# A change to a kernel

A Trainium2 kernel in Tile for eight cores. Each change is traced through the code before it is run; then its result is given, and at the end why.

## The inputs

The reference program's inputs, by name, type and shape, before any split over the cores:

~~~text
L0_attn_a_x: bfloat16 [2, 2048, 256]
L0_attn_a_w_qkv: bfloat16 [256, 768]
L0_attn_a_w_out: bfloat16 [256, 256]
L0_attn_a_pos_bias: bfloat16 [44, 16]
L0_attn_a_scale_embed: bfloat16 [44, 16]
L0_attn_a_if_gain: bfloat16 [16]
L0_attn_b_Wqkv: bfloat16 [256, 768]
L0_attn_b_Wo: bfloat16 [256, 256]
L0_ffn_W1: bfloat16 [8, 1024, 256]
L0_ffn_b1: bfloat16 [8, 1024]
L0_ffn_W2: bfloat16 [8, 256, 1024]
L0_ffn_b2: bfloat16 [8, 256]
~~~

## The kernel

This version passes the check below.

~~~python
import numpy as np
import ml_dtypes
import concourse.bass as bass
from concourse import mybir
BF = mybir.dt.bfloat16
F32 = mybir.dt.float32
AF = mybir.ActivationFunctionType
ALU = mybir.AluOpType
GROUP = [list(range(8))]
DIAG = [128, 96, 384]
EPS = 1e-5
def input_shard_spec():
    w = ("core_a", "core_b", "hbm")
    return {
        "L0_ffn_W1": (w, None, None),
        "L0_ffn_b1": (w, None),
        "L0_ffn_W2": (w, None, None),
        "L0_ffn_b2": (w, None),
    }
def _consts():
    p = np.arange(128)
    c = {}
    c["ident"] = np.eye(128)
    c["hmask"] = (p[:, None] // 16 == np.arange(8)[None, :]).astype(float)
    c["pmask"] = ((p[:, None] // 16) % 2 == np.arange(2)[None, :]).astype(float)
    gs = np.zeros((128, 128))
    gm = np.zeros((128, 2))
    for h in range(16):
        gs[h, p // 16 == h % 8] = 1.0
        gm[h, h // 8] = 1.0
    c["gsel"] = gs
    c["gmask"] = gm
    return c
def _rope():
    inv = 1.0 / 10000.0 ** (np.arange(0, 16, 2, dtype=np.float32) / 16)
    fr = np.outer(np.arange(2048, dtype=np.float32), inv)
    emb = np.concatenate([fr, fr], -1)
    e = np.arange(128) % 16
    tab = np.stack([np.cos(emb).T[e], np.sin(emb).T[e]], 1)
    return tab.reshape(128, 2, 4, 512).transpose(2, 0, 1, 3)
def kernel(tc, ins, outs):
    nc = tc.nc
    bf = ml_dtypes.bfloat16
    cdict = _consts()
    offs, n = {}, 0
    for k, v in cdict.items():
        offs[k] = (n, n + v.shape[1])
        n += v.shape[1]
    cb_dram = nc.inline_tensor(np.concatenate(list(cdict.values()), 1).astype(bf), name="cbf")
    rope_dram = nc.inline_tensor(_rope().astype(bf), name="crope")
    fl = np.ones((8, 128, 2), np.float32)
    for r in (0, 4):
        fl[r, :, 0] = 0.0
        fl[r, :96, 1] = 0.0
    flag_dram = nc.inline_tensor(fl, name="cflag")
    x_d = ins["L0_attn_a_x"].rearrange("b t c -> (b t) c")
    out_d = outs[0].rearrange("b t c -> (b t) c")
    pid = nc.sync.partition_id()
    pidv = nc.vector.partition_id()
    with tc.sbuf_pool(name="per", bufs=1) as per, tc.sbuf_pool(name="wk", bufs=2) as wk, \
            tc.psum_pool(name="psm", bufs=1) as psm, \
            tc.tile_pool(name="dr", bufs=1, space=bass.MemoryType.DRAM) as dr:
        cnt = [0]
        state = {"mm": [6, 7, 0, 1, 2, 3], "i": 0}
        def bank(b, shape, dt=F32):
            cnt[0] += 1
            return psm.tile(shape, dt, name=f"ps{cnt[0]}", offset=2048 * b)
        def mm(shape, dt=F32):
            l = state["mm"]
            state["i"] += 1
            return bank(l[state["i"] % len(l)], shape, dt)
        def AP(t, dims):
            return bass.AP(tensor=t.tensor, offset=t.offset, ap=[list(t.ap[0])] + dims)
        xb = per.tile([128, 7, 256], BF, name="xb")
        hs = nc.s_assert_within((pid * 512 + 3712) & 4095, 0, 3712,
                                skip_runtime_bounds_check_because="a multiple of 512 plus 128, modulo 4096, is at most 3712")
        nc.sync.dma_start(out=xb[:, 0:3, :], in_=x_d[bass.ds(hs, 384), :].rearrange("(n p) c -> p n c", p=128))
        x_own = x_d[bass.ds(pid * 512, 512), :].rearrange("(n p) c -> p n c", p=128)
        nc.sync.dma_start(out=xb[:, 3:4, :], in_=x_own[:, 0:1, :])
        nc.sync.dma_start(out=xb[:, 4:7, :], in_=x_own[:, 1:4, :])
        flg = per.tile([128, 2], F32, name="flg")
        nc.sync.dma_start(out=flg[:], in_=flag_dram[bass.ds(pid, 1), :, :].rearrange("o p c -> (o p) c"))
        cb = per.tile([128, n], BF, name="cb")
        nc.scalar.dma_start(out=cb[:], in_=cb_dram[:, :])
        wa = per.tile([128, 2, 768], BF, name="wa")
        nc.scalar.dma_start(out=wa[:], in_=ins["L0_attn_a_w_qkv"].rearrange("(k p) n -> p k n", p=128))
        sem_in = per.tile([44, 16], BF, name="sem_in")
        nc.scalar.dma_start(out=sem_in[:], in_=ins["L0_attn_a_scale_embed"][:, :])
        pbr = per.tile([1, 704], BF, name="pbr")
        nc.scalar.dma_start(out=pbr[:], in_=ins["L0_attn_a_pos_bias"].rearrange("(o a) b -> o (a b)", o=1))
        gain = per.tile([16, 1], BF, name="gain")
        nc.scalar.dma_start(out=gain[:], in_=ins["L0_attn_a_if_gain"].rearrange("(a b) -> a b", b=1))
        z = wk.tile([128, 2688], BF, name="Ph")
        nc.gpsimd.memset(z[:], 0.0)
        Dm = [dr.tile([128, 2688], BF, name=f"Dm{i}") for i in range(4)]
        Dh = dr.tile([40, 1280], BF, name="Dh")
        nc.sync.dma_start(out=Dh[:, :], in_=z[0:40, 0:1280])
        nc.sync.dma_start(out=Dm[0][:, :], in_=z[:])
        w1 = per.tile([128, 8, 256], BF, name="w1")
        nc.scalar.dma_start(out=w1[:], in_=ins["L0_ffn_W1"].rearrange("g (k p) n -> p (g k) n", p=128))
        w2 = per.tile([128, 2, 1024], BF, name="w2")
        nc.scalar.dma_start(out=w2[:], in_=ins["L0_ffn_W2"].rearrange("g (k p) n -> p (g k) n", p=128))
        wo_raw = per.tile([128, 2, 256], BF, name="wo_raw")
        nc.scalar.dma_start(out=wo_raw[:], in_=ins["L0_attn_a_w_out"].rearrange("(k p) n -> p k n", p=128))
        b1n = per.tile([8, 128], BF, name="b1n")
        nc.sync.dma_start(out=b1n[:], in_=ins["L0_ffn_b1"].rearrange("g (k p) -> (g k) p", p=128))
        b2 = per.tile([1, 256], BF, name="b2")
        nc.sync.dma_start(out=b2[:], in_=ins["L0_ffn_b2"][:, :])
        wbq = per.tile([128, 2, 768], BF, name="wbq")
        nc.scalar.dma_start(out=wbq[:], in_=ins["L0_attn_b_Wqkv"].rearrange("(k p) n -> p k n", p=128))
        tabs = per.tile([128, 2, 512], BF, name="tabs")
        nc.sync.dma_start(out=tabs[:], in_=rope_dram[bass.ds(pid & 3, 1), :, :, :].rearrange("o p s t -> (o p) s t"))
        for i in range(1, 4):
            nc.sync.dma_start(out=Dm[i][:, :], in_=z[:])
        wob = per.tile([128, 2, 256], BF, name="wob")
        nc.scalar.dma_start(out=wob[:], in_=ins["L0_attn_b_Wo"].rearrange("(k p) n -> p k n", p=128))
        def C(k):
            return cb[:, offs[k][0]:offs[k][1]]
        ident = C("ident")
        nhalf = per.tile([128, 8], F32, name="nhalf")
        nc.vector.memset(nhalf[:], -0.5)
        ones1 = per.tile([1, 128], BF, name="ones1")
        nc.vector.memset(ones1[:], 1.0)
        zrow = per.tile([1, 272], BF, name="zrow")
        nc.vector.memset(zrow[:], 0.0)
        kT = per.tile([128, 2, 896], BF, name="kT")
        qe = per.tile([128, 2, 600], BF, name="qe")
        qo = per.tile([128, 2, 600], BF, name="qo")
        for t_ in (qe, qo):
            nc.vector.memset(t_[:, :, 0:40], 0.0)
            nc.vector.memset(t_[:, :, 548:600], 0.0)
        V = per.tile([128, 12, 16, 17], BF, name="V")
        nc.gpsimd.memset(V[:, :, :, 16:17], 1.0)
        pmf = per.tile([128, 2], F32, name="pmf")
        nc.gpsimd.tensor_copy(pmf[:], C("pmask"))
        x1 = per.tile([128, 4, 256], F32, name="x1")
        x2 = per.tile([128, 4, 256], F32, name="x2")
        M = per.tile([128, 2, 256], BF, name="M")
        bM = per.tile([1, 256], BF, name="bM")
        woa = per.tile([128, 2, 256], BF, name="woa")
        def ln_stats(xs, nb, nm):
            st = wk.tile([128, nb, 6], F32, name="st" + nm)
            mv = wk.tile([128, nb, 2], F32, name="mv" + nm)
            for b in range(nb):
                nc.vector.bn_stats(st[:, b, :], xs(b))
            for b in range(nb):
                nc.vector.bn_aggr(mv[:, b, :], st[:, b, :])
            ve = wk.tile([128, nb], F32, name="ve" + nm)
            nc.vector.tensor_scalar(ve[:], mv[:, :, 1], EPS, None, op0=ALU.add)
            rs = wk.tile([128, nb], F32, name="rs" + nm)
            nc.gpsimd.tensor_tensor(rs[:], ve[:], nhalf[:, 0:nb], op=ALU.pow)
            return mv, rs
        def norm_T(x, mv, rs, b, dst, nm, act, bk=None):
            xn = wk.tile([128, 256], BF, name="xn" + nm)
            nc.vector.tensor_scalar(xn[:], x, mv[:, b, 0:1], rs[:, b:b + 1], op0=ALU.subtract, op1=ALU.mult)
            tp = mm([128, 2, 128], BF) if bk is None else bank(bk, [128, 2, 128], BF)
            for k in range(2):
                nc.tensor.transpose(tp[:, k, :], xn[:, 128 * k:128 * k + 128], ident)
            (nc.scalar.copy if act else nc.vector.tensor_copy)(dst, tp[:])
        def ffn_blk(x, dst, nm, bk, act):
            mv, rs = ln_stats(lambda b: x, 1, nm)
            xT_ = wk.tile([128, 2, 128], BF, name="fT" + nm)
            norm_T(x, mv, rs, 0, xT_[:], nm, act, bk)
            ps = bank(bk, [128, 256])
            nc.tensor.matmul(ps[:], lhsT=ones1[:], rhs=bM[:], start=True, stop=False)
            for k in range(2):
                nc.tensor.matmul(ps[:], lhsT=xT_[:, k, :], rhs=M[:, k, :], start=False, stop=(k == 1))
            nc.vector.tensor_tensor(dst, ps[:], x, op=ALU.add)
        def attn_out(src, wo, xres, xdst, nm, bk, act):
            rec = wk.tile([128, 16], F32, name="rec" + nm)
            nc.vector.reciprocal(rec[:], src[:, :, 16])
            at = wk.tile([128, 16, 16], BF, name="at" + nm)
            nc.vector.tensor_tensor(at[:], src[:, :, 0:16], AP(rec[:], [[1, 16], [0, 16]]), op=ALU.mult)
            tp = bank(bk, [128, 2, 128], BF)
            for k in range(2):
                nc.tensor.transpose(tp[:, k, :], at[:, 8 * k:8 * k + 8, :].rearrange("p a b -> p (a b)"), ident)
            aT = wk.tile([128, 2, 128], BF, name="aT" + nm)
            (nc.scalar.copy if act else nc.vector.tensor_copy)(aT[:], tp[:])
            ps = bank(bk, [128, 256])
            for k in range(2):
                nc.tensor.matmul(ps[:], lhsT=aT[:, k, :], rhs=wo[:, k, :], start=(k == 0), stop=(k == 1))
            nc.vector.tensor_tensor(xdst, ps[:], xres, op=ALU.add)
        xT = per.tile([128, 2, 896], BF, name="xT")
        def qproj(a, b):
            for ct in range(2):
                ps = mm([128, 512])
                for k in range(2):
                    nc.tensor.matmul(ps[:, 0:b - a], lhsT=wa[:, k, 128 * ct:128 * ct + 128], rhs=xT[:, k, 384 + a:384 + b], start=(k == 0), stop=(k == 1))
                nc.vector.tensor_copy(qe[:, ct, 40 + a:40 + b], ps[:, 0:b - a])
                nc.scalar.copy(qo[:, ct, 39 + a:39 + b], ps[:, 0:b - a])
        def kproj(a, b):
            for ct in range(2):
                ps = mm([128, 512])
                for k in range(2):
                    nc.tensor.matmul(ps[:, 0:b - a], lhsT=wa[:, k, 256 + 128 * ct:384 + 128 * ct], rhs=xT[:, k, a:b], start=(k == 0), stop=(k == 1))
                nc.scalar.copy(kT[:, ct, a:b], ps[:, 0:b - a])
        def vproj(b):
            a, nt = (128 * b, 128) if b < 7 else ((384 - 96 + 128 * (b - 7), 128) if b < 11 else (344, 40))
            ps = mm([128, 256])
            for k in range(2):
                nc.tensor.matmul(ps[0:nt, :], lhsT=xT[:, k, a:a + nt], rhs=wa[:, k, 512:768], start=(k == 0), stop=(k == 1))
            src = ps[0:nt, :].rearrange("p (h d) -> p h d", d=16)
            if b in (0, 1, 2, 7, 11):
                f = 1 if b == 7 else 0
                nc.scalar.activation(V[0:nt, b, :, 0:16], src, AF.Copy, scale=flg[0:nt, f:f + 1])
            else:
                nc.scalar.copy(V[0:nt, b, :, 0:16], src)
        mvA, rsA = ln_stats(lambda b: xb[:, b, :], 4, "a")
        for b in (3, 2, 1, 0):
            norm_T(xb[:, b, :], mvA, rsA, b, xT[:, :, 128 * b:128 * b + 128], "a", act=True)
        sprep = per.tile([44, 8, 16], BF, name="sprep")
        nc.gpsimd.tensor_copy(sprep[:], AP(sem_in[:], [[0, 8], [1, 16]]))
        seps = mm([128, 64])
        nc.tensor.matmul(seps[:, 0:44], lhsT=sprep[:].rearrange("p a b -> p (a b)"), rhs=ident[0:44, 0:44], start=True, stop=True)
        sew = per.tile([128, 44], F32, name="sew")
        nc.vector.tensor_scalar(sew[:], seps[:, 0:44], 1.0, 0.25, op0=ALU.add, op1=ALU.mult)
        wse = per.tile([128, 44, 8], BF, name="wse")
        nc.gpsimd.tensor_tensor(wse[:], AP(C("hmask"), [[0, 44], [1, 8]]), AP(sew[:], [[1, 44], [0, 8]]), op=ALU.mult)
        for b in (0, 1, 2, 7, 11):
            f = 1 if b == 7 else 0
            nc.gpsimd.tensor_scalar(V[:, b, :, 16], V[:, b, :, 16], flg[:, f:f + 1], None, op0=ALU.mult)
        mvH, rsH = ln_stats(lambda b: xb[:, 4 + b, :], 3, "h")
        for b in range(3):
            norm_T(xb[:, 4 + b, :], mvH, rsH, b, xT[:, :, 512 + 128 * b:640 + 128 * b], "h", act=(b != 0))
        kproj(256, 640)
        qproj(0, 256)
        kproj(0, 256)
        def prep_ffn():
            w2T = wk.tile([128, 8, 256], BF, name="w2T", bufs=1)
            for o8 in range(8):
                tp = mm([128, 2, 128], BF)
                for k in range(2):
                    nc.tensor.transpose(tp[:, k, :], w2[:, k, 128 * o8:128 * o8 + 128], ident)
                nc.scalar.copy(w2T[:, o8, :].rearrange("p (a b) -> p a b", a=2), tp[:])
            b1p = mm([128, 8], BF)
            nc.tensor.transpose(b1p[:], b1n[:], ident[0:8, 0:8])
            b1T = per.tile([128, 8], BF, name="b1T")
            nc.scalar.copy(b1T[:], b1p[:])
            for k in range(2):
                ps = mm([128, 256])
                for o8 in range(8):
                    nc.tensor.matmul(ps[:], lhsT=w1[:, o8, 128 * k:128 * k + 128], rhs=w2T[:, o8, :], start=(o8 == 0), stop=(o8 == 7))
                nc.scalar.copy(M[:, k, :], ps[:])
            ps = mm([1, 256])
            for o8 in range(8):
                nc.tensor.matmul(ps[:], lhsT=b1T[:, o8:o8 + 1], rhs=w2T[:, o8, :], start=(o8 == 0), stop=False)
            nc.tensor.matmul(ps[:], lhsT=ident[0:1, 0:1], rhs=b2[:], start=False, stop=True)
            nc.scalar.copy(bM[:], ps[:])
            grhs = per.tile([16, 2], BF, name="grhs")
            gf = per.tile([16, 1], F32, name="gf")
            nc.gpsimd.tensor_copy(gf[:], gain[:])
            nc.gpsimd.tensor_scalar(grhs[:], C("gmask")[0:16, :], gf[:, 0:1], None, op0=ALU.mult)
            gps = mm([128, 2])
            nc.tensor.matmul(gps[:], lhsT=C("gsel")[0:16, :], rhs=grhs[:], start=True, stop=True)
            gv = per.tile([128, 2], F32, name="gv")
            nc.scalar.copy(gv[:], gps[:])
            for k in range(2):
                nc.scalar.activation(woa[:, k, :], wo_raw[:, k, :], AF.Copy, scale=gv[:, k:k + 1])
        wrot = per.tile([128, 2, 2, 16, 16], BF, name="wrot")
        def prep_wrot():
            for k in range(2):
                src = wbq[:, k, 0:512].rearrange("p (w h d) -> p w h d", d=16, w=2)
                nc.gpsimd.tensor_scalar(wrot[:, k, :, :, 0:8], src[:, :, :, 8:16], -1.0, None, op0=ALU.mult)
                nc.gpsimd.tensor_copy(wrot[:, k, :, :, 8:16], src[:, :, :, 0:8])
        Phs = {}
        Phh = per.tile([40, 80, 16], BF, name="Phh")
        def scores_a(prod, lo, nt, pt, halo):
            for hf, (s0, s1) in enumerate(((0, 32), (32, 44))):
                sc = bank(4 + hf, [128, 512])
                w = 16 * (s1 - s0)
                nc.tensor.matmul(sc[0:nt, 0:w], lhsT=ones1[:, 0:nt], rhs=pbr[:, 16 * s0:16 * s1], start=True, stop=False, skip_group_check=True)
                order = list(range(s0, min(s1, 41), 2)) + list(range(s0 + 1, min(s1, 41), 2)) + list(range(max(s0, 41), s1))
                if halo:
                    order = [sl for sl in order if sl < 41]
                for ct in range(2):
                    for sl in order:
                        c0 = 16 * (sl - s0) + 8 * ct
                        nc.tensor.matmul(sc[0:nt, c0:c0 + 8], lhsT=prod[ct][:, sl, lo:lo + nt], rhs=wse[:, sl, :],
                                         start=False, stop=(ct == 1 and sl == order[-1]), skip_group_check=True)
                nc.scalar.activation(pt[0:nt, 16 * s0:16 * s1], sc[0:nt, 0:w], AF.Exp)
        def skew(dram, pitch, pt, nt, hold):
            sk = bass.AP(tensor=dram.tensor, offset=dram.offset, ap=[[pitch + 16, nt], [1, 656]])
            nc.sync.dma_start(out=sk, in_=pt[0:nt, 0:656])
            nc.sync.dma_start(out=hold[:].rearrange("p t h -> p (t h)"), in_=dram)
        def block_a1(i):
            n0 = 168 if i == 0 else 128
            s_lo = -40 if i == 0 else 128 * i
            prod = [wk.tile([128, 44, 168], BF, name="prod", bufs=3) for _ in range(2)]
            d = n0 - 128
            for ct in range(2):
                for par in range(2):
                    ns = 21 - par
                    qs = (qe, qo)[par][:, ct, s_lo + 40:s_lo + 40 + n0]
                    kk = kT[:, ct, 384 + s_lo:384 + s_lo + n0]
                    pieces = [(nc.vector, 0, 10), (nc.vector, 10, ns)]
                    if ct == 1 and par == 1:
                        pieces = [(nc.vector, 0, 10), (nc.gpsimd, 10, 15), (nc.gpsimd, 15, 20)]
                    for (eng, j0, j1) in pieces:
                        eng.tensor_tensor(prod[ct][:, par + 2 * j0:par + 2 * j1 - 1:2, 0:n0],
                                          bass.AP(tensor=qs.tensor, offset=qs.offset + 2 * j0, ap=[list(qs.ap[0]), [2, j1 - j0], [1, n0]]),
                                          AP(kk, [[0, j1 - j0], [1, n0]]), op=ALU.mult)
                kd = kT[:, ct, 384 + 128 * i - 128:384 + 128 * i]
                qd = qe[:, ct, 40 + 128 * i:168 + 128 * i]
                nc.gpsimd.tensor_tensor(prod[ct][:, 41:43, d:n0], AP(qd, [[0, 2], [1, 128]]), AP(kd, [[32, 2], [1, 128]]), op=ALU.mult)
                nc.gpsimd.tensor_tensor(prod[ct][:, 43, d:n0], qd, kT[:, ct, 128 * i:128 + 128 * i], op=ALU.mult)
            if i == 0:
                pth = wk.tile([40, 704], BF, name="pth")
                scores_a(prod, 0, 40, pth, True)
                skew(Dh[:, :], 1280, pth, 40, Phh)
            pt = wk.tile([128, 704], BF, name="pt")
            scores_a(prod, d, 128, pt, False)
            Phs[i] = wk.tile([128, 168, 16], BF, name="Ph")
            skew(Dm[i][:, :], 2688, pt, 128, Phs[i])
            Wd = wk.tile([128, 3, 16, 17], BF, name="Wd")
            for di in range(3):
                vb = {0: 2, 1: 7, 2: 0}[di] + i
                pp_ = pt[:, 656 + 16 * di:672 + 16 * di]
                nc.gpsimd.tensor_tensor(Wd[:, di], V[:, vb], AP(pp_, [[1, 16], [0, 17]]), op=ALU.mult)
            return Wd
        xg = per.tile([128, 4, 2, 128], BF, name="xg")
        def block_a2(i, Wd):
            bk = 6 + i % 2
            act = i == 0
            o = bank(bk, [128, 16, 17])
            of = o[:].rearrange("p h e -> p (h e)")
            for di in range(3):
                nc.tensor.matmul(of, lhsT=ident, rhs=Wd[:, di].rearrange("p h e -> p (h e)"), start=(di == 0), stop=False, skip_group_check=True)
            for h in range(16):
                if i == 0:
                    nc.tensor.matmul(o[0:40, h, :], lhsT=Phh[:, 40:80, h], rhs=V[0:40, 11, h, :], start=False, stop=False, skip_group_check=True)
                else:
                    nc.tensor.matmul(o[0:40, h, :], lhsT=Phs[i - 1][:, 128:168, h], rhs=V[:, 2 + i, h, :], start=False, stop=False, skip_group_check=True)
            for h in range(16):
                nc.tensor.matmul(o[:, h, :], lhsT=Phs[i][:, 0:128, h], rhs=V[:, 3 + i, h, :], start=False, stop=(h == 15), skip_group_check=True)
            attn_out(o, woa, xb[:, 3 + i, :], x1[:, i, :], "A", bk, act)
            ffn_blk(x1[:, i, :], x2[:, i, :], "f", bk, act)
            mv, rs = ln_stats(lambda b: x2[:, i, :], 1, "g")
            norm_T(x2[:, i, :], mv, rs, 0, xg[:, i], "g", act, bk)
        QM = per.tile([128, 4, 2, 2, 128], BF, name="QM")
        KT = [per.tile([128, 4, 2, 128], BF, name=f"KT{c}") for c in range(4)]
        VB = [per.tile([128, 4, 16, 17], BF, name=f"VB{c}") for c in range(4)]
        for c in range(4):
            nc.gpsimd.memset(VB[c][:, :, :, 16:17], 1.0)
        acc = [per.tile([128, 16, 17], F32, name=f"acc{q}") for q in range(4)]
        accd = set()
        def gather(dst, src):
            with tc.collective(replica_groups=GROUP, shared_outs=[dst[:]], sems=1) as cc:
                (recv,) = cc.sems
                cc.remote_dma_broadcast_einops(dst[:], src, remote_sem=recv, repeat="R p f -> S p R f")
                cc.wait_inc(recv, 16, acquire=[dst[:]])
        def rope(c, w, bk, dst):
            ps = bank(bk, [128, 2, 2, 128])
            for ct in range(2):
                for k in range(2):
                    o_ = 256 * w + 128 * ct
                    nc.tensor.matmul(ps[:, 0, ct, :], lhsT=wbq[:, k, o_:o_ + 128], rhs=xg[:, c, k, :], start=(k == 0), stop=(k == 1))
                for k in range(2):
                    nc.tensor.matmul(ps[:, 1, ct, :], lhsT=wrot[:, k, w, 8 * ct:8 * ct + 8, :].rearrange("p a b -> p (a b)"),
                                     rhs=xg[:, c, k, :], start=(k == 0), stop=(k == 1))
            m_ = wk.tile([128, 2, 2, 128], BF, name="ropem")
            for s in range(2):
                nc.vector.tensor_tensor(m_[:, s], ps[:, s], AP(tabs[:, s, 128 * c:128 * c + 128], [[0, 2], [1, 128]]), op=ALU.mult)
            nc.vector.tensor_tensor(dst, m_[:, 0], m_[:, 1], op=ALU.add)
        def qkv_b(c):
            b0 = 6 + c % 2
            bs = [b0, 0, 1] if c == 0 else [b0, b0, b0]
            kv = wk.tile([128, 512], BF, name="kv")
            rope(c, 1, bs[0], kv[:, 0:256].rearrange("p (a b) -> p a b", a=2))
            ps = bank(bs[1], [128, 256])
            for k in range(2):
                nc.tensor.matmul(ps[:], lhsT=xg[:, c, k, :], rhs=wbq[:, k, 512:768], start=(k == 0), stop=(k == 1))
            (nc.scalar.copy if c == 0 else nc.vector.tensor_copy)(kv[:, 256:512], ps[:])
            every = wk.tile([128, 8, 512], BF, name="every")
            gather(every, kv[:])
            qr = wk.tile([128, 2, 128], BF, name="qr")
            rope(c, 0, bs[2], qr[:])
            for par in range(2):
                nc.vector.tensor_scalar(QM[:, c, :, par, :], qr[:], pmf[:, par:par + 1], None, op0=ALU.mult)
            base = nc.s_assert_within(pidv & 4, 0, 4, skip_runtime_bounds_check_because="only bit 2 is kept")
            nc.vector.tensor_copy(KT[c][:].rearrange("p s a t -> p s (a t)"), every[:, bass.ds(base, 4), 0:256])
            nc.vector.tensor_copy(VB[c][:, :, :, 0:16], every[:, bass.ds(base, 4), 256:512].rearrange("p s (h d) -> p s h d", d=16))
        stn = [0]
        def bpass(q, ks):
            O = bank(4, [128, 16, 17])
            nc.tensor.matmul(O[:].rearrange("p h e -> p (h e)"), lhsT=ones1[:], rhs=zrow[:], start=True, stop=False, skip_group_check=True)
            tiles = [(c, ct, gp, sp) for c in ks for ct in range(2) for gp in range(2) for sp in range(2)]
            pend = []
            def flush(c, ct, gp, sp, pt, last):
                for u in range(2):
                    for s in range(2):
                        for par in range(2):
                            h = 8 * ct + 2 * (2 * gp + u) + par
                            nc.tensor.matmul(O[:, h, :], lhsT=pt[:, u, s, par, :], rhs=VB[c][:, 2 * sp + s, h, :],
                                             start=False, stop=(last and u + s + par == 3), skip_group_check=True)
            for (c, ct, gp, sp) in tiles:
                st = bank(2 * (stn[0] % 2), [128, 2, 2, 2, 128])
                stn[0] += 1
                for s in range(2):
                    for u in range(2):
                        p0 = 32 * (2 * gp + u)
                        nc.tensor.matmul(st[:, u, s], lhsT=KT[c][p0:p0 + 32, 2 * sp + s, ct, :],
                                         rhs=QM[p0:p0 + 32, q, ct], start=True, stop=True)
                pt = wk.tile([128, 2, 2, 2, 128], BF, name="pb", bufs=3)
                nc.scalar.activation(pt[:], st[:], AF.Exp, scale=0.25)
                pend.append((c, ct, gp, sp, pt))
                if len(pend) > 1:
                    flush(*pend.pop(0), False)
            flush(*pend.pop(0), True)
            if q in accd:
                nc.vector.tensor_tensor(acc[q][:], O[:], acc[q][:], op=ALU.add)
            else:
                nc.vector.tensor_copy(acc[q][:], O[:])
                accd.add(q)
        def tail(q):
            bk = 6 + q % 2
            x3 = wk.tile([128, 256], F32, name="x3")
            attn_out(acc[q], wob, x2[:, q, :], x3[:], "B", bk, q == 3)
            fin = wk.tile([128, 256], BF, name="fin")
            ffn_blk(x3[:], fin[:], "t", bk, q == 3)
            ev = wk.tile([128, 8, 256], BF, name="ev")
            gather(ev, fin[:])
            nc.sync.dma_start(out=out_d[:, :].rearrange("(r i p) c -> i p r c", r=8, p=128)[q], in_=ev[:])
        for b in (11, 3, 2, 7, 0):
            vproj(b)
        wds = {}
        wds[0] = block_a1(0)
        prep_ffn()
        kproj(640, 896)
        qproj(256, 512)
        for b in (4, 8, 1, 5, 9, 6, 10):
            vproj(b)
        prep_wrot()
        block_a2(0, wds[0])
        qkv_b(0)
        for i in range(1, 4):
            wds[i] = block_a1(i)
            block_a2(i, wds[i])
            qkv_b(i)
        bpass(0, [0])
        bpass(0, [1])
        bpass(1, [0, 1])
        bpass(0, [2])
        bpass(1, [2])
        bpass(2, [0, 1, 2])
        bpass(0, [3])
        tail(0)
        bpass(1, [3])
        tail(1)
        bpass(2, [3])
        tail(2)
        bpass(3, [0, 1, 2, 3])
        tail(3)
~~~

## The check

Each version is built for the chip and then run in the instruction-level simulator with its race detector on. The run must end, and the outputs must be finite and agree with the reference within bounds. A version can fail by a data race, a semaphore race, a deadlock, NaN or inf, wrong values, a read of memory that it has not written, or a refusal by the build. The simulator fills memory that was never written with NaN and refuses most reads of bytes that still belong to an earlier tile. Tile gives a tile its slot at its first write; tiles of one tag take their slots in the order in which the code first writes them, while other ready work may be reordered; a deadlock over slots is found when the kernel is built.

## Change 1, to the kernel above

~~~diff
--- before.py
+++ after.py
@@ -61,7 +61,7 @@
             tc.psum_pool(name="psm", bufs=1) as psm, \
             tc.tile_pool(name="dr", bufs=1, space=bass.MemoryType.DRAM) as dr:
         cnt = [0]
-        state = {"mm": [6, 7, 0, 1, 2, 3], "i": 0}
+        state = {"mm": [6, 7, 0, 1], "i": 0}
         def bank(b, shape, dt=F32):
             cnt[0] += 1
             return psm.tile(shape, dt, name=f"ps{cnt[0]}", offset=2048 * b)
@@ -264,20 +264,24 @@
                 nc.gpsimd.tensor_copy(wrot[:, k, :, :, 8:16], src[:, :, :, 0:8])
         Phs = {}
         Phh = per.tile([40, 80, 16], BF, name="Phh")
-        def scores_a(prod, lo, nt, pt, halo):
-            for hf, (s0, s1) in enumerate(((0, 32), (32, 44))):
-                sc = bank(4 + hf, [128, 512])
-                w = 16 * (s1 - s0)
-                nc.tensor.matmul(sc[0:nt, 0:w], lhsT=ones1[:, 0:nt], rhs=pbr[:, 16 * s0:16 * s1], start=True, stop=False, skip_group_check=True)
-                order = list(range(s0, min(s1, 41), 2)) + list(range(s0 + 1, min(s1, 41), 2)) + list(range(max(s0, 41), s1))
-                if halo:
-                    order = [sl for sl in order if sl < 41]
-                for ct in range(2):
+        def scores_a(jobs):
+            scs = []
+            for (prod, lo, nt, pt, halo, b0) in jobs:
+                sc = [bank(b0 + hf, [128, 512]) for hf in range(2)]
+                for hf, (s0, s1) in enumerate(((0, 32), (32, 44))):
+                    nc.tensor.matmul(sc[hf][0:nt, 0:16 * (s1 - s0)], lhsT=ones1[:, 0:nt], rhs=pbr[:, 16 * s0:16 * s1], start=True, stop=False, skip_group_check=True)
+                scs.append(sc)
+            for ct in range(2):
+                for (prod, lo, nt, pt, halo, b0), sc in zip(jobs, scs):
+                    order = list(range(0, 41, 2)) + list(range(1, 41, 2)) + ([] if halo else [41, 42, 43])
                     for sl in order:
-                        c0 = 16 * (sl - s0) + 8 * ct
-                        nc.tensor.matmul(sc[0:nt, c0:c0 + 8], lhsT=prod[ct][:, sl, lo:lo + nt], rhs=wse[:, sl, :],
-                                         start=False, stop=(ct == 1 and sl == order[-1]), skip_group_check=True)
-                nc.scalar.activation(pt[0:nt, 16 * s0:16 * s1], sc[0:nt, 0:w], AF.Exp)
+                        hf = sl // 32
+                        c0 = 16 * (sl - 32 * hf) + 8 * ct
+                        nc.tensor.matmul(sc[hf][0:nt, c0:c0 + 8], lhsT=prod[ct][:, sl, lo:lo + nt], rhs=wse[:, sl, :],
+                                         start=False, stop=(ct == 1 and sl == (31, order[-1])[hf]), skip_group_check=True)
+                    if ct == 1:
+                        nc.scalar.activation(pt[0:nt, 0:512], sc[0][0:nt, :], AF.Exp)
+                        nc.scalar.activation(pt[0:nt, 512:704], sc[1][0:nt, 0:192], AF.Exp)
         def skew(dram, pitch, pt, nt, hold):
             sk = bass.AP(tensor=dram.tensor, offset=dram.offset, ap=[[pitch + 16, nt], [1, 656]])
             nc.sync.dma_start(out=sk, in_=pt[0:nt, 0:656])
@@ -294,7 +298,7 @@
                     kk = kT[:, ct, 384 + s_lo:384 + s_lo + n0]
                     pieces = [(nc.vector, 0, 10), (nc.vector, 10, ns)]
                     if ct == 1 and par == 1:
-                        pieces = [(nc.vector, 0, 10), (nc.gpsimd, 10, 15), (nc.gpsimd, 15, 20)]
+                        pieces = [(nc.vector, 0, 10), (nc.vector, 10, 15), (nc.gpsimd, 15, 20)] if i == 0 else [(nc.vector, 0, 10), (nc.gpsimd, 10, 15), (nc.gpsimd, 15, 20)]
                     for (eng, j0, j1) in pieces:
                         eng.tensor_tensor(prod[ct][:, par + 2 * j0:par + 2 * j1 - 1:2, 0:n0],
                                           bass.AP(tensor=qs.tensor, offset=qs.offset + 2 * j0, ap=[list(qs.ap[0]), [2, j1 - j0], [1, n0]]),
@@ -303,22 +307,24 @@
                 qd = qe[:, ct, 40 + 128 * i:168 + 128 * i]
                 nc.gpsimd.tensor_tensor(prod[ct][:, 41:43, d:n0], AP(qd, [[0, 2], [1, 128]]), AP(kd, [[32, 2], [1, 128]]), op=ALU.mult)
                 nc.gpsimd.tensor_tensor(prod[ct][:, 43, d:n0], qd, kT[:, ct, 128 * i:128 + 128 * i], op=ALU.mult)
+            pt = wk.tile([128, 704], BF, name="pt")
+            jobs = [(prod, d, 128, pt, False, 4)]
             if i == 0:
                 pth = wk.tile([40, 704], BF, name="pth")
-                scores_a(prod, 0, 40, pth, True)
+                jobs.insert(0, (prod, 0, 40, pth, True, 2))
+            scores_a(jobs)
+            if i == 0:
                 skew(Dh[:, :], 1280, pth, 40, Phh)
-            pt = wk.tile([128, 704], BF, name="pt")
-            scores_a(prod, d, 128, pt, False)
             Phs[i] = wk.tile([128, 168, 16], BF, name="Ph")
             skew(Dm[i][:, :], 2688, pt, 128, Phs[i])
+            return pt
+        xg = per.tile([128, 4, 2, 128], BF, name="xg")
+        def block_a2(i, pt):
             Wd = wk.tile([128, 3, 16, 17], BF, name="Wd")
             for di in range(3):
                 vb = {0: 2, 1: 7, 2: 0}[di] + i
                 pp_ = pt[:, 656 + 16 * di:672 + 16 * di]
                 nc.gpsimd.tensor_tensor(Wd[:, di], V[:, vb], AP(pp_, [[1, 16], [0, 17]]), op=ALU.mult)
-            return Wd
-        xg = per.tile([128, 4, 2, 128], BF, name="xg")
-        def block_a2(i, Wd):
             bk = 6 + i % 2
             act = i == 0
             o = bank(bk, [128, 16, 17])
@@ -420,13 +426,13 @@
             ev = wk.tile([128, 8, 256], BF, name="ev")
             gather(ev, fin[:])
             nc.sync.dma_start(out=out_d[:, :].rearrange("(r i p) c -> i p r c", r=8, p=128)[q], in_=ev[:])
+        wds = {}
+        wds[0] = block_a1(0)
+        kproj(640, 896)
+        qproj(256, 512)
         for b in (11, 3, 2, 7, 0):
             vproj(b)
-        wds = {}
-        wds[0] = block_a1(0)
         prep_ffn()
-        kproj(640, 896)
-        qproj(256, 512)
         for b in (4, 8, 1, 5, 9, 6, 10):
             vproj(b)
         prep_wrot()
~~~

### Trace

1. The diff in order.
 - `state["mm"]` drops banks 2 and 3, so the rotation is 6, 7, 0, 1.
 - `scores_a` takes a list of jobs, each with a first bank `b0`. It opens two banks per job, runs `ct` outermost, and picks the bank by `sl // 32`.
 - In `block_a1(0)`, for `ct == 1 and par == 1`, one product piece (10 to 15) moves from GpSimd to Vector.
 - `pt` is created before `pth`, both jobs go into one `scores_a`, and the halo uses banks 2 and 3. `block_a1` returns `pt`.
 - The `Wd` products move from `block_a1` to the start of `block_a2`.
 - `block_a1(0)`, `kproj(640, 896)` and `qproj(256, 512)` now precede the first `vproj` loop and `prep_ffn`.

2. Bank rotation. `state["i"]` is incremented before use, so the first `mm` tile is in bank 7, then 0, 1, 6, 7. Each helper evacuates its tile before its next `mm` request, so a tile waiting for its bank waits only on earlier code. The explicit users of 6, 7, 0 and 1 are `block_a2`, `qkv_b`, `tail` and the score tiles of `bpass`; all shared these banks before. Each tile is at most 2048 bytes ([128, 512] fp32). Fewer banks mean more waiting and no cycle.

3. Who holds banks 2 and 3? `jobs.insert(0, (prod, 0, 40, pth, True, 2))` gives the halo tiles these two. No `mm` tile lies there now, and `bpass` writes `bank(2 * (stn[0] % 2), ...)`, which covers banks 0-1 or 2-3, long after both halo activations. The main job has banks 4 and 5, next used by `block_a1(1)`, and bank 4 later by `O`. Four distinct banks are open in `scores_a(jobs)`, and their first writes are the four bias matmuls in code order, so no tile in the set waits for another.

4. Accumulation bits. Could one group's start wipe another's partial sums? The Trainium skill's page on PSUM says a `first_mm` matmul clears the bits of the 2 KiB bank it writes, on the quadrants written. The starts write bank 2 (columns 0:512), bank 3 (0:192), bank 4 (0:512) and bank 5 (0:192), once each, before any product matmul. For the halo, nt = 40 touches quadrants 0 and 1, and every later halo matmul writes the same 40 partitions. Each product matmul adds 8 columns onto bias with bits set. Interleaved matmuls from elsewhere go to other banks, so the four groups are independent.

5. Column and bank indices, by hand. `order` is 0, 2, ..., 40, then 1, 3, ..., 39, then 41, 42, 43 for the main job. Slot 0: bank 0 of the pair, c0 = 0 for ct 0 and 8 for ct 1. Slot 30: c0 = 480. Slot 32: `hf = 1`, c0 = 0. Slot 40: c0 = 128. Slot 43, ct 1: c0 = 184, ending at 192. The old columns were `16 * (sl - s0) + 8 * ct` with s0 = 0 or 32, which are the same values.

6. Stop flags. The test is `sl == (31, order[-1])[hf]`. In the first bank the last slot issued is 31, since the even ones up to 30 come earlier. In the second bank it is 43, or 39 for the halo. Both are the last writes to their banks, and both activations follow all matmuls of that job.

7. Are unwritten PSUM columns read? The halo skips slots 41 to 43, but `sc[1][0:nt, 0:192]` was filled by the bias matmul there, so columns 144:192 are finite. `skew` takes only `pt[0:nt, 0:656]` anyway. For the main job all 44 slots are written. While the halo activation reads banks 2 and 3, PE proceeds in 4 and 5: no shared bank.

8. The moved product piece. For par = 1, j0 = 10, j1 = 15 the destination slice is `21:30:2`, slots 21, 23, 25, 27, 29: five. The source starts 20 columns in, with dims [2, 5], [1, 168]. The next piece writes 31 to 39 and the first writes 1 to 19, so odd slots 1 to 39 are all covered. Both SBUF inputs start at partition 0, so the quadrant warning of the Trainium skill's page on VectorE is not met; all operands are SBUF bf16. For i = 1 to 3 the old split stands.

9. Inputs of the earlier `block_a1(0)`. It reads `qe` columns 0 to 207 (base 0, offset up to 40, width 168) and `qo` up to 205. The memset covers 0:40 and `qproj(0, 256)` covers 40:296 of `qe` and 39:295 of `qo`. `kT` is read at 344:512, 256:416 and 0:128, all written by `kproj(256, 640)` and `kproj(0, 256)`. `wse` and `pbr` are written earlier. Nothing from the delayed `vproj` is needed, since the V reader moved.

10. The moved `Wd`. In `block_a2(0, wds[0])` the argument is `pt`. It reads `V[:, 2]`, `V[:, 7]`, `V[:, 0]`, written by the first `vproj` loop; that loop now runs after `block_a1(0)` but before `block_a2(0)`. For i = 1 it reads blocks 3, 8 and 1, and for i = 3, blocks 5, 10 and 3, all projected before. The column-16 scaling by `flg` also comes earlier. GpSimd operands are all SBUF, and `Wd` is written before its identity matmuls.

11. Slot lives. Tag `pt` has two slots: `pt` of block 0 takes one and is read until `block_a2(0)`; block 1 takes the other; block 2 needs the first after `block_a2(0)` has finished, which the code places earlier. `prod` has three: block 0 uses two, block 1 the third and then the first once block 0's ct 0 matmuls end. Does the new `ct` outermost order hold slots in a loop? Those matmuls depend only on block 0's own products, so it does not. `Wd` has two slots, one per block, consumed in the same function. `Ph` order stays z, Phs[0], Phs[1], Phs[2], Phs[3]; Phs[0] is last read in `block_a2(1)`, before Phs[2] is written.

12. DRAM skew. The order remains zero fill, skewed store, read back, on tracked tiles; the halo ends at 39 * 1296 + 656 = 51200 = 40 * 1280 elements, exactly inside. `skew(Dh...)` now follows both jobs, and its source `pth` was written in full by both halo activations.

13. Other reordering. `kproj(640, 896)` writes `kT` 640:896 and `qproj(256, 512)` writes `qe` 296:552; `block_a1(0)` reads neither range. `prep_ffn` still precedes `block_a2(0)`, which needs `woa`, `M` and `bM`. No tile grows, so space is unchanged, and the collectives are not altered.

14. Weighing. The riskiest new access is four accumulation groups open at once, with the halo in banks 2 and 3; it is closed by the distinct `b0` values and the mm list without 2 and 3. The delayed V reader is closed by the `vproj` loops ahead of `block_a2(0)`. No fault was found, so the forecast is that the version passes.

Verdict before the run: it passes the check (chance of passing: 92 in 100).

### Result

The version passed the check.

## Why change 1 passed

A near version read memory that it had not written, or went out of bounds:

~~~text
concourse.bass_interp.WorkerFailure: Worker process crashed during simulation: 1 (exit code 1), 2 (exit code 1), 3 (exit code 1), 4 (exit code 1), 5 (exit code 1), 6 (exit code 1), 7 (exit code 1), 8 (exit code 1)
Worker 1 raised RuntimeError: Attempt to read data for sbuf tensor V_166 (id: 28) accessed memory that's partially uninitialized
(The other workers' errors are in this exception's `raised`, and on stderr.)
~~~

From that version to this one:

~~~diff
--- before.py
+++ after.py
@@ -318,4 +318,7 @@
             Phs[i] = wk.tile([128, 168, 16], BF, name="Ph")
             skew(Dm[i][:, :], 2688, pt, 128, Phs[i])
+            return pt
+        xg = per.tile([128, 4, 2, 128], BF, name="xg")
+        def block_a2(i, pt):
             Wd = wk.tile([128, 3, 16, 17], BF, name="Wd")
             for di in range(3):
@@ -323,7 +326,4 @@
                 pp_ = pt[:, 656 + 16 * di:672 + 16 * di]
                 nc.gpsimd.tensor_tensor(Wd[:, di], V[:, vb], AP(pp_, [[1, 16], [0, 17]]), op=ALU.mult)
-            return Wd
-        xg = per.tile([128, 4, 2, 128], BF, name="xg")
-        def block_a2(i, Wd):
             bk = 6 + i % 2
             act = i == 0
~~~

The delicate point is `V`. The change moves `wds[0] = block_a1(0)` ahead of `for b in (11, 3, 2, 7, 0):` with `vproj(b)`. Before the change that loop came first, so the `Wd` products could stand in `block_a1`. At the new call only `nc.gpsimd.memset(V[:, :, :, 16:17], 1.0)` and the `flg` scaling of column 16 have touched `V`; columns 0 to 15 are unwritten.

The near version still computed `Wd` inside `block_a1`. For i = 0 it therefore read `V[:, vb]` for blocks 2, 7 and 0 before their projection. Its message, "V_166 ... partially uninitialized", fits a block of which one column in 17 is written. The message does not name the instruction; the likely one is the GpSimd product at di = 0. Only the place of that code differs between the versions: here `block_a1` ends with `return pt`, and `block_a2(i, pt)` makes `Wd` after the first `vproj` loop has written blocks 2, 7 and 0.

The deciding rule comes from the code and the message: a read must follow its write in the traced code, since Tile orders it only behind earlier writers. The simulator's pass settles nothing about a chip; none was run.

The trace in hindsight. The forecast was right. Step 10 decided it: it named blocks 2, 7 and 0 for i = 0 and placed the first `vproj` loop before `block_a2(0)`; step 9 had already noted that `block_a1(0)` no longer needs `V`. Step 2 is false in "Each tile is at most 2048 bytes", said just after listing the score tiles of `bpass`: `st` has 8 × 128 fp32 values, 4096 bytes, two banks, as step 3 itself uses. The `mm` tiles do fit 2048. The other steps' counts hold, among them the halo end 39 × 1296 + 656 = 51200. The result settles, for the simulator, the doubts over the four open groups and the slot order in step 11. No step rested on left-out lines.

To carry over. When a producer loop is moved behind a function that used to follow it, list every read in that function of the produced buffer and check that each has moved behind the loop too; a memset of one column does not cover the rest.
